# A change to a kernel

A Trainium2 kernel in raw Bass. Each change is traced through the code before it is run; then its result is given, and at the end why.

## The inputs

From the reference program:

~~~python
kernel_name = 'mk_xattn_ffn_d1_seqx_r8_f5a9f1'
~~~

The reference program's inputs, by name, type and shape:

~~~text
x: float32 [16, 256, 128]
ctx_1024: float32 [16, 64, 128]
L0_xattn_Wk: float32 [128, 128]
L0_xattn_Wv: float32 [128, 128]
L0_xattn_bv: float32 [128]
L0_xattn_Wq: float32 [128, 128]
L0_xattn_bq: float32 [128]
L0_xattn_Wo: float32 [128, 128]
L0_xattn_bo: float32 [128]
L0_ffn_Wr: float32 [128, 8]
L0_ffn_br: float32 [8]
L0_ffn_W1: float32 [8, 128, 512]
L0_ffn_b1: float32 [8, 512]
L0_ffn_g1: float32 [8, 512]
L0_ffn_be1: float32 [8, 512]
L0_ffn_W2: float32 [8, 512, 128]
L0_ffn_b2: float32 [8, 128]
L0_ffn_g2: float32 [8, 128]
L0_ffn_be2: float32 [8, 128]
~~~

## The kernel

This version passes the check below. Parts that the changes do not touch are left out, as marked.

~~~python
import concourse.bass as bass
import numpy as np
from concourse import mybir
from contextlib import ExitStack
F32, F16, BF16, U32, I32 = (mybir.dt.float32, mybir.dt.float16, mybir.dt.bfloat16, mybir.dt.uint32,
                            mybir.dt.int32)
ALU = mybir.AluOpType
ACT = mybir.ActivationFunctionType
AX = mybir.AxisListType
class Count:
    def __init__(self, sem):
        self.sem, self.n = sem, 0
# ... lines 13 to 15 left out
def build(nc, A, out):
    P = 128
    B, S, D = A["x"].shape
    KEYS = A["ctx_1024"].shape[1]
    TOKENS = B * S
    TILES = TOKENS // P
    E, _, F = A["L0_ffn_W1"].shape
    K = 2
    FC = F // P
    GT = 4
# ... lines 26 to 28 left out
    CTX_TILES = B * KEYS // P
# ... lines 30 to 46 left out
    assert GT * P == 2 * S and 2 * KEYS == P
    ctx = ExitStack()
    with ctx:
# ... lines 50 to 53 left out
        bank = [ctx.enter_context(nc.psum_tensor(f"bank{i}", [P, 512], F32)) for i in range(8)]
# ... lines 55 to 62 left out
        ones = sb("ones", [P, P])
# ... lines 64 to 97 left out
        kb = sb("kb", [TILES, B, KEYS])
        ident_sc = [wkq[:, :], woT[:, 0:P]]
        minus16 = twos[:, 0:P // 2].bitcast(F16)
        kb_room = sb("kb_room", [P, (TILES - FIRST) * KEYS])
        kb_tile = [sb("kb_tile0", [FIRST, FIRST, KEYS]),
                   kb_room[0:TILES - FIRST, :].rearrange("p (i k) -> p i k", k=KEYS)]
# ... lines 104 to 110 left out
        w1h, w1l, w2h, w2l = ([sb(f"{name}_{c}", [P, E * WS], F16) for c in range(FC)]
# ... lines 112 to 146 left out
        ex = sb("ex", [P, GT, KEYS])
        prob = sb("prob", [P, GT, KEYS])
# ... lines 149 to 191 left out
        s2, vv = ([sb(f"{name}_{n}", [P, 1]) for n in range(4)] for name in ("s2", "vv"))
        sd, rs = ([sb(f"{name}_{n}", [P, 2]) for n in range(4)] for name in ("sd", "rs"))
# ... lines 194 to 258 left out
        def per_key(t):
            return t.rearrange("p (i a) -> p i a", a=1).to_broadcast([P, GT, KEYS])
# ... lines 261 to 452 left out
        def gpsimd(eng):
            eng.memset(ones[:, :], 1.0).then_inc(s_ones, 1)
            eng.wait_ge(s_ones, 1)
            eng.affine_select(out=ident[:, :], in_=ones[:, :], compare_op=ALU.is_equal, fill=0.0, base=0,
# ... lines 457 to 492 left out
            for n in range(2):
                eng.affine_select(out=square_mask[n][:, 1:P + 1], in_=ones[:, :], compare_op=ALU.is_equal, fill=0.0,
# ... lines 495 to 505 left out
            eng.affine_select(out=tri[:, :, :], in_=ones[:, 0:E * E].rearrange("p (a b) -> p a b", a=E),
                              compare_op=ALU.is_ge, fill=0.0, base=0, pattern=[[1, E], [-1, E]],
                              channel_multiplier=0).then_inc(s_const, 1)
            for n in range(2):
                c, first = (FIRST, 0) if n == 0 else (TILES - FIRST, FIRST)
                from_act(eng, f"key_bias{n}")
                for b in range(c // 2):
                    of_tile = kb[0:c, first // 2 + b:first // 2 + b + 1, :].to_broadcast([c, 2, KEYS])
                    t = eng.affine_select(out=kb_tile[n][:, 2 * b:2 * b + 2, :], in_=of_tile, compare_op=ALU.is_equal,
                                          fill=0.0, base=-2 * b, pattern=[[-1, 2], [0, KEYS]], channel_multiplier=1)
# ... lines 516 to 553 left out
                    n = min(E, table.shape[1] - j)
                    eng.load(half_regs[0:n], table[:, j:j + n])
                    rows[:] = [eng.snap(r, min_val=0, max_val=E * REGION + (SPARE - 1) * P) for r in half_regs[0:n]]
                if j >= NW:
                    eng.wait_ge(s_ans[(j - NW) % NZ], answered(j - NW))
                eng.dma_start(words_of[:, j % NW, :], slot_words[bass.ds(rows[j % E], P), D:]).then_inc(s_word[j % NS], 16)
            for j in range(LEAD):
                words(j)
            for p in range(SLOT_TILES + 4):
                if 0 <= p - 4 < SLOT_TILES:
                    answer(p - 4)
                if p + LEAD < SLOT_TILES:
                    words(p + LEAD)
                if p % 3 == 2 and p // 3 < GT:
                    payload_out(GROUPS - 1, 1, p // 3)
        @block.tensor
        def tensor(eng):
            def mm(dst, lhsT, rhs, start=True, stop=True):
                return eng.matmul(dst, lhsT, rhs, start=start, stop=stop)
            def mm_beside(dst, lhsT, rhs, start=False):
                return eng.matmul(dst, lhsT, rhs, start=start, stop=False, skip_group_check=True)
            done = []
            def ctxT(h):
                eng.wait_ge(ld_ctx[h], 16)
                for c in range(4):
                    t = eng.transpose(bank[2 + h][:, c * P:(c + 1) * P], cx[:, h * 4 + c, :], ident[:, :])
                ends(p_setup, PE_SETUP, f"ctxT{h}", done, t)
            def keys(h):
                from_act(eng, "vb" if h else "ctxT0")
                to = bank[7 if h else 4][:, :]
                ends(p_setup, PE_SETUP, f"keys{h}", done, mm(to, wkq[:, :], cxT[:, h * 512:(h + 1) * 512]))
            def key_bias(h):
                from_act(eng, "ctxT1" if h else "key_col")
                ends(p_setup, PE_SETUP, f"key_bias{h}", done,
                     mm(bank[5][0:TILES, :], kb_col[:, :], cxT[:, h * 512:(h + 1) * 512]))
            def sd_rows(n):
                eng.wait_ge(s_sd, n + 1)
                tiles = slice(0, FIRST) if n == 0 else slice(FIRST, TILES)
                if n == 0:
                    from_act(eng, "ctxT0")
                c = tiles.stop - tiles.start
                ends(p_setup, PE_SETUP, f"sdT{n}", done,
                     eng.transpose(bank[2][0:c, 256:256 + P], dev1[:, tiles], ident[:, :]))
            def values(v):
                tiles = range(3 * v, min(3 * v + 3, CTX_TILES))
                from_act(eng, ("vb", "keys1", "values1")[v])
                if v == 2:
                    eng.wait_ge(s_tot, 1)
                to = bank[7 if v == 1 else 6][:, 0:len(tiles) * (D + E)]
                mm(to, ones[0:1, :], repeat(vb_row[:, :], len(tiles)), stop=False)
                for c, n in enumerate(tiles):
                    t = mm(to[:, c * (D + E):(c + 1) * (D + E)], cxT[:, n * P:(n + 1) * P], wvo[:, :], False,
                           n == tiles[-1])
                ends(p_setup, PE_SETUP, f"values{v}", done, t)
            def xT_(g):
                eng.wait_ge(ld_x[g], 16)
                if g >= 1:
                    eng.wait_ge(s_xT, g)
                for i in range(GT):
                    t = eng.transpose(bank[0][:, i * P:(i + 1) * P], x[:, g * GT + i, :], ident[:, :])
                t.then_inc(p_xT, 1)
            def score_bias(g):
                n, first = (0, 0) if g * GT < FIRST else (1, FIRST)
                if g >= 1:
                    eng.wait_ge(s_prob, g)
                if g in (0, FIRST // GT):
                    eng.wait_ge(s_sel, n + 1)
                    from_act(eng, f"sdT{n}")
                mm(bank[1][:, 0:GT * KEYS], sdT[n][:, :],
                   kb_tile[n][:, g * GT - first:(g + 1) * GT - first, :].rearrange("p i k -> p (i k)"), stop=False)
            def score_of(g, tiles):
                eng.wait_ge(s_xT, g + 1)
                for i in tiles:
                    b = 2 * g + i // 2
                    t = mm(bank[1][:, i * KEYS:(i + 1) * KEYS], xT[g % 2][:, i * P:(i + 1) * P],
                           kq[:, b * KEYS:(b + 1) * KEYS], False, i == GT - 1)
                if GT - 1 in tiles:
                    t.then_inc(p_score, 1)
            def skip(g):
                if g >= 1:
# ... lines 634 to 639 stand in the diff
                    eng.wait_ge(s_pT, g)
                for q in range(2):
                    t = eng.transpose(bank[2][:, q * P:(q + 1) * P], prob[:, 2 * q:2 * q + 2, :].rearrange("p b k -> p (b k)"), ident[:, :])
                t.then_inc(p_pT, 1)
            def attend(g):
                eng.wait_ge(s_pT, g + 1)
                for i in range(GT):
                    b, q = i // 2, i % 2
                    rows = slice(b * KEYS, (b + 1) * KEYS)
                    t = mm_beside(attn(b, q), pT[rows, q, :], vo[rows, g, :])
                t.then_inc(p_attn, 1)
            def base_start():
                eng.wait_ge(s_const, 1)
                from_act(eng, "key_bias1")
                mm_beside(base, ones[0:1, :], as_row(region0[0:1, :], GT), True)
            def ranks(g):
                m = mask[g % 2]
                eng.wait_ge(s_mask, g + 1)
                mm_beside(base, below[:, :], m[:, :])
                for d in range(1, GT):
                    t = mm_beside(base[:, d * E:], onesb[:, :], m[:, 0:(GT - d) * E])
                t.then_inc(p_rank, 1)
            def base_next(g):
                m = mask[g % 2]
                eng.wait_ge(s_pos, g + 1)
                mm_beside(base, not_below[:, :], m[:, :])
                for d in range(1, GT):
                    t = mm_beside(base[:, 0:(GT - d) * E], onesb[:, :], m[:, d * E:])
                if g == GROUPS - 1:
                    t.then_inc(p_base, 1)
                else:
                    rows_next(g)
            def rows_next(g):
                m = mask[g % 2]
                n = max(g + 1 - AHEAD, 0)
                for i in range(GT):
                    t = mm_beside(rows_by[:, n * E:], onesb[:, :], as_row(m[:, i * E:(i + 1) * E], LEVELS - 1 - n))
                t.then_inc(p_base, 1)
            def gains():
                eng.wait_ge(ld_gb, 32)
                from_act(eng, "values0")
                ends(p_setup, PE_SETUP, "gains", done,
                     eng.transpose(bank[6][:, 0:2 * NB], gb[:, :], ident[0:2 * NB, 0:2 * NB]))
            def totals():
                eng.wait_ge(s_ss, 2 * FC)
                eng.wait_ge(s_ss3, 1)
                eng.wait_ge(s_rows_, 1)
                mm(bank[6][:, 0:2 * FC + 1], ones[:, :], ss[:, :]).then_inc(p_tot, 1)
            def w_rows(h, part):
                first = h * H * FC
                if part == 0:
                    eng.wait_ge(ld_b2, 16)
                    eng.wait_ge(s_gm, 1)
                    eng.wait_ge(ld_w2[h], 16)
                    if h:
                        from_act(eng, "values1")
                    mm(bank[6 + h][0:2, :], second[:, :], half(b2row, h), stop=False)
                for n in range(first + part * H * FC // 2, first + (part + 1) * H * FC // 2):
                    at_d = (n // FC) % H * D
                    t = mm(bank[6 + h][0:2, at_d:at_d + D], gm[:, n, :], w2f[:, n, :], False,
                           n % (H * FC) == H * FC - 1)
                if part:
                    t.then_inc(p_rows, 1)
            def low_to(k):
                if k == 0:
                    from_act(eng, "values2")
                elif k == 1:
                    eng.wait_ge(s_rows_, 2)
                else:
                    eng.wait_ge(s_low, k - 1)
                return bank[6 + k % 2][:, :]
            def up_low(n):
                to = low_to(n)
                eng.wait_ge(s_w1h, n + 1)
                mm(to, ident_sc[0], unit_in(w1f[:, :], n), stop=False)
                mm(to, minus16, unit(w1h, n), False).then_inc(p_low, 1)
            def down_low(n):
                to = low_to(UP_BY_PE + n)
                eng.wait_ge(s_w2h, n + 1)
                mm(to, ident_sc[1], unit_in(w2_flat, n), stop=False)
                mm(to, minus16, unit(w2h, n), False).then_inc(p_low, 1)
            def places(n):
                eng.wait_ge(s_place, n + 1)
                if n == 0:
                    eng.wait_ge(s_xT, GROUPS)
                else:
                    eng.wait_ge(s_x2, GROUPS)
                to, c = place_bank(n), (WHOLE, N_TAB - WHOLE)[n]
                mm(to[0:1, 0:c], place[0:c, n, 0:1], ident[0:c, 0:c])
                mm(to[0:1, P:P + c // PACK], place[0:c, n, 1:2], digit_of[0:c, 0:c // PACK]).then_inc(p_place, 1)
            eng.wait_ge(s_ones, 1)
            eng.wait_ge(ld_wkq, 48)
            ends(p_setup, PE_SETUP, "wr_mean", done, mm(bank[6][:, 256:256 + E], ones[:, :], wr[:, :]))
            ends(p_setup, PE_SETUP, "wkq", done, mm(bank[0][:, 0:D], WK, WQ))
            eng.wait_ge(s_ident, 1)
            ctxT(0)
            eng.wait_ge(ld_bq, 16)
            ends(p_setup, PE_SETUP, "key_col", done,
                 mm(bank[1][:, 0:TILES], WK, bcol[:, 0:1].to_broadcast([P, TILES])))
            eng.wait_ge(c_wrc, 1)
            eng.wait_ge(ld_wo, 16)
            ends(p_setup, PE_SETUP, "wo", done, mm(bank[6][:, 0:D + E], WO, ident_wr[:, :]))
            eng.wait_ge(c_wkq, 1)
            keys(0)
            key_bias(0)
            xT_(0)
            ctxT(1)
            sd_rows(0)
            from_act(eng, "wo")
            eng.wait_ge(ld_wv, 16)
            mm(bank[7][:, 0:D + E], WV, woT[:, :])
            eng.wait_ge(ld_bvo, 32)
            mm(bank[7][0:1, 256:256 + D + E], bcol[:, 1:2], woT[:, :], stop=False)
            ends(p_setup, PE_SETUP, "wvo", done,
                 mm(bank[7][0:1, 256:256 + D + E], bcol[:, 2:3], ident_wr[:, :], start=False))
            from_act(eng, "keys0")
            score_bias(0)
            score_of(0, range(GT))
            values(0)
            skip(0)
            xT_(1)
            probT(0)
            from_act(eng, "values0")
            attend(0)
            score_bias(1)
            score_of(1, range(GT))
            key_bias(1)
            keys(1)
            gains()
            base_start()
            xT_(2)
# ... lines 771 to 782 stand in the diff
                        score_of(n + 1, range(GT // 2))
                    if n in (3, 6):
                        from_act(eng, f"values{n // 3}")
                    attend(n)
                if n == 1:
                    sd_rows(1)
                    from_act(eng, "keys1")
                if n == 2:
                    ranks(1)
                if n == 1:
                    score_bias(n + 1)
                if n < GROUPS - 1:
                    score_of(n + 1, range(GT // 2 if n > 1 else 0, GT))
                if n > 2:
                    if n == GROUPS:
                        down_low(0)
# ... lines 799 to 804 stand in the diff
                if n < GROUPS - 2:
                    xT_(n + 2)
                if n < GROUPS - 1:
                    skip(n + 1)
                if n == 2:
                    values(1)
                if n == 3:
                    w_rows(0, 0)
                    w_rows(0, 1)
                if n == 4:
                    w_rows(1, 0)
                if n == 5:
                    w_rows(1, 1)
                    values(2)
                if n == 6:
                    up_low(0)
                if n == 7:
                    places(0)
                    up_low(1)
                    up_low(2)
            down_low(2)
            base_next(GROUPS - 1)
            down_low(3)
            places(1)
            eng.wait_ge(s_prob, GROUPS)
            eng.wait_ge(s_pT, GROUPS)
            off = {}
            def up(j):
                hi, lo = (xsT[j % NX][:, n, :] for n in range(2))
                eng.wait_ge(s_row[j % NX], 16 * (j // NX + 1))
                for c in range(FC):
                    dst = psH[j % 3][:, c * P:(c + 1) * P]
                    wh, wl = (chunk(t, j, c) for t in (w1h, w1l))
                    mm(dst, wh, hi, True, False)
                    mm(dst, wh, lo, False, False)
                    t = mm(dst, wl, hi, False, True)
                t.then_inc(p_h, 1)
            def down_hi(j):
                ps = psY[j % 3]
                eng.wait_ge(s_rh, j + 1)
                if j >= 3:
                    eng.wait_ge(s_u, j - 2)
                for c in range(FC):
                    mm_beside(ps[:, 0:D + 1], hl[j % 3][:, c, 0, :], chunk(w2h, j, c, P + 1), c == 0)
                    mm_beside(ps[:, 0:D], hl[j % 3][:, c, 0, :], chunk(w2l, j, c))
            def down_lo(j):
                ps = psY[j % 3]
                eng.wait_ge(s_rl, j + 1)
                for c in range(FC):
                    hi, lo = (hl[j % 3][:, c, n, :] for n in range(2))
                    mm_beside(ps[:, D + 1:D + 1 + 2 * P], hi, hl[j % 3][:, c, :, :])
                    t = mm_beside(ps[:, 0:D + 1], lo, chunk(w2h, j, c, P + 1))
                t.then_inc(p_y, 1)
            def chunk(t, j, c, n=P):
                return t[c][:, bass.ds(off[j], n)]
            def addresses(j):
                e_ = (regs[j // PACK] >> (BITS * (j % PACK) + P.bit_length() - 1)) & (E - 1)
                off[j] = eng.snap(e_ * WS, min_val=0, max_val=(E - 1) * WS)
                for c in range(FC):
                    for t in (w1h, w1l):
                        eng.lower_ap(chunk(t, j, c), for_matmul_weights=True)
                    eng.lower_ap(chunk(w2h, j, c, P + 1))
                    eng.lower_ap(chunk(w2l, j, c))
            def shares_turned():
                eng.wait_ge(s_share, 1)
                for g in range(0, GROUPS, 2):
                    t = eng.transpose(psX[0][0:2 * GT * E, g // 2 * P:(g // 2 + 1) * P],
                                      shares[:, 0, g:g + 2, :, :].rearrange("p g i e -> p (g i e)"), ident[:, :])
                t.then_inc(p_share, 1)
            def offset_sums(g):
                if g == 0:
                    eng.wait_ge(ld_be2, 16 * 2 * GT)
                    eng.wait_ge(s_shareT, 1)
                elif 2 <= g < 5:
                    eng.wait_ge(s_rl, SLOT_TILES - 4 + g)
                elif g >= 5:
                    eng.wait_ge(s_u, SLOT_TILES - 7 + g)
                to = offset_bank(g)[:, :]
                of = slice(g % 2 * GT * E, (g % 2 + 1) * GT * E)
                t = mm(to, partsT[of, g // 2 * P:(g // 2 + 1) * P], be2_diag[of, :], True, g < 2)
                if g >= 2:
                    t = mm(to, ident[:, :], group(x2, g)[:, :, 0:D], False, g not in FIRST_BY_PE)
                if g in FIRST_BY_PE:
                    eng.wait_ge(s_back[g], 16 * K * (GROUPS - 2))
                    t = mm(to, ident[:, :], ya[g][0], False, True)
# ... lines 890 to 914 left out
        def scalar(eng):
# ... lines 916 to 950 left out
            def probs(g):
# ... lines 952 to 954 left out
                for i in range(GT):
                    n, to = g * GT + i, by_place(i)
                    t = eng.activation(ex[:, to, :], bank[1][:, i * KEYS:(i + 1) * KEYS], ACT.Exp, bias=nmax[:, i:i + 1],
# ... lines 958 to 1026 left out
            eng.activation(prob[0:1, 0, 0:1], ones[0:1, 0:1], ACT.Exp).then_inc(c_exp, 1)
# ... lines 1028 to 1144 left out
            eng.activation(y1[:, 0:1], ones[:, 0:1], ACT.Sqrt)
# ... lines 1146 to 1170 left out
        def vector(eng):
# ... lines 1172 to 1226 left out
            def maxima(g):
# ... lines 1228 to 1230 left out
                smx.up(eng.tensor_reduce(smax[:, :], bank[1][:, 0:GT * KEYS].rearrange("p (i k) -> p i k", i=GT),
# ... lines 1232 to 1685 left out
~~~

## The check

Each version is built for the chip and then run in the instruction-level simulator with its race detector on. The run must end, and the outputs must be finite and agree with the reference within bounds. A version can fail by a data race, a semaphore race, a deadlock, NaN or inf, wrong values, a read of memory that it has not written, or a refusal by the build. The simulator fills memory that was never written with NaN and refuses most reads of bytes that still belong to an earlier tile.

## Change 1, to the kernel above

~~~diff
--- before.py
+++ after.py
@@ -634,6 +634,10 @@
                     eng.wait_ge(s_x2, g)
                 for i in range(GT):
                     mm_beside(attn(i // 2, i % 2), xT[g % 2][:, i * P:(i + 1) * P], ident_wr[:, :], i % 2 == 0)
+            ones_b = ones[:, :].bitcast(BF16)
+            def keep(n):
+                for _ in range(n):
+                    mm(bank[1][:, GT * KEYS:], ones_b[:, 0:P], ones_b)
             def probT(g):
                 eng.wait_ge(s_norm, g + 1)
                 if g >= 1:
@@ -771,12 +775,14 @@
             skip(1)
             for n in range(1, GROUPS + 1):
                 if n == 1:
+                    keep(6)
                     ranks(0)
                 if n >= 2:
                     base_next(n - 2)
                 if n == 5:
                     totals()
                 if n < GROUPS:
+                    keep(5)
                     probT(n)
                     if 1 < n < GROUPS - 1:
                         score_bias(n + 1)
@@ -799,6 +805,7 @@
                         down_low(1)
                         eng.wait_ge(s_tab, 1)
                         regs = pack_regs(eng, 0, W_PACKS)
+                    keep(5)
                     ranks(n - 1)
                     if n == GROUPS:
                         rows_next(n - 1)
~~~

### Trace

1. Hunks in order.
 - Hunk 1 adds `ones_b = ones[:, :].bitcast(BF16)` and `keep(n)`: n matmuls into `bank[1][:, GT * KEYS:]`, both operands from `ones_b`, default start and stop, no wait, no increment.
 - Hunk 2 adds `keep(6)` before `ranks(0)` at n = 1, and `keep(5)` before `probT(n)` for n < GROUPS.
 - Hunk 3 adds `keep(5)` before `ranks(n - 1)` inside `if n > 2`.

2. Shapes and operands. `assert GT * P == 2 * S and 2 * KEYS == P` gives KEYS = 64, so GT * KEYS = 256 and the output is columns 256..511 of bank 1: 256 fp32, 1 KiB, inside one 2 KiB bank. `ones` is [128, 128] fp32, so the bitcast is [128, 256] BF16. The stationary operand is [128, 128], the moving one [128, 256], the output [128, 256]. Shapes agree, and both operands are SBUF.

3. Are the bytes written and finite? `eng.memset(ones[:, :], 1.0).then_inc(s_ones, 1)` writes them, and the tensor queue has `eng.wait_ge(s_ones, 1)` before its first matmul. An fp32 1.0 splits into BF16 0.0 and 1.0, so the products are finite. No printed line reads columns 256..511 of bank 1.

4. Does `start=True` in `keep` damage a score sum? The Trainium skill's PSUM page says a first matmul clears the written bits of the whole bank in its quadrants, so a `keep` between `score_bias(g)` and the last `score_of(g)` would lose a partial sum. Before the loop, `score_bias(1)` and `score_of(1, range(GT))` are complete. At n = 1, `keep(6)` and `keep(5)` precede `score_bias(2)`, and `score_of(2, range(0, 4))` follows with no `keep` between.

5. For n = 3, `keep(5)` precedes `probT(3)`. Then come `score_bias(4)`, `score_of(4, range(2))`, `attend(3)`, and `score_of(4, range(2, 4))`, and only then the second `keep(5)`. At n = GROUPS - 1 no further scores are issued, and at n = GROUPS only the `keep` before `ranks` remains. The group is closed each time (`i == GT - 1`), and clearing bits leaves data alone. Values survive.

6. Who else touches bank 1 then? `maxima(g)` on the vector engine reads `bank[1][:, 0:GT * KEYS]`. `probs(g)` on the scalar engine reads `bank[1][:, i * KEYS:(i + 1) * KEYS]`. Both span all four quadrants. The columns are disjoint from those of `keep`, but the bank and quadrants are the same. The PSUM page states that a TensorE write with another engine's read in one bank and quadrant collides even at disjoint columns, and that guarding must be by bank.

7. Is there an order at n = 3? `score_of(4, range(2, 4))` ends in `t.then_inc(p_score, 1)`, the fifth increment, which announces the scores for reading. The next tensor instructions are the five of `keep(5)`, since `down_low` and `pack_regs` are for the last trip. No wait intervenes. The wait that proves the readers finished is `eng.wait_ge(s_prob, g)` in `score_bias(g)`, one trip later for g = 5. `ranks(2)` has its wait on `s_mask` after `keep`, not before it.

8. Does the other site close it? At n = 3, `keep(5)` sits before `probT(3)`, whose `eng.wait_ge(s_norm, g + 1)` is the wait that would follow the softmax of group 3. `base_next(1)` waits `s_pos` for group 1 only, which does not name the probabilities of group 3. At n = 1, `keep(6)` follows `skip(1)` with its `s_x2` wait for the earlier group; whether that orders `maxima(1)` depends on left-out lines.

9. Could the readers be held back instead? They have to run after `p_score`, which fires before `keep`, and `keep` increments nothing. Neither direction is ordered in the lines shown.

10. Deadlock and semaphore counts: `keep` adds no increment or wait, so every threshold is unchanged. Writes of successive `keep` calls share one queue, and matmuls complete in program order.

11. Weighing. Accumulation, shapes, finiteness and semaphores hold. What remains is the unordered PE write into bank 1 against vector and scalar reads of the same bank, met in the loop whatever the schedule. A check that compared only bytes would let it through, since the columns are disjoint. Counting bank conflicts, the forecast is a data race.

Verdict before the run: it fails with a data race (chance of passing: 35 in 100).

### Result

The version failed with a data race.

~~~text
PsumBankConflict: PSUM bank conflict (core 0): PE WRITE(bank1) and the earlier DVE READ(bank1) both use PSUM bank 1, partitions 0-31, and nothing orders them: the earlier instruction is DVE instruction #66 and engine PE is only synchronized with DVE instructions through #56.
Prior Instruction I-9529 : DVE TensorReduce wait:S[exp]>=1 out=[dt.float32@smax_set:[[4, 128], [1, 4]]] in=[dt.float32@bank1_set:[[512, 128], [64, 4], [1, 64]]] op=AluOpType.max axis=AxisListType.X  update:S[chain_max]++1
Current Instruction I-2238 :  PE Matmult out=[dt.float32@bank1_set+256:[[512, 128], [1, 256]]] in=[dt.bfloat16@ones_set:[[256, 128], [1, 256]], dt.bfloat16@ones_set:[[256, 128], [1, 128]]] start_tensor_calc=True stop_tensor_calc=True tile_size=(128, 128) tile_position=(0, 0) 
~~~

## Trying a fix

Step 6 found this kind of fault. The message pairs PE's write at `bank1_set+256` with DVE instruction #66, the `TensorReduce` of `maxima`; PE is synchronized only through #56. Bank 2 suits `keep`: `attend` already waited on `s_pT`. Trip 2 must also wait for the `sdT1` copy.

~~~diff
--- before.py
+++ after.py
@@ -638,5 +638,5 @@
             def keep(n):
                 for _ in range(n):
-                    mm(bank[1][:, GT * KEYS:], ones_b[:, 0:P], ones_b)
+                    mm(bank[2][:, 2 * P:], ones_b[:, 0:P], ones_b)
             def probT(g):
                 eng.wait_ge(s_norm, g + 1)
@@ -783,4 +783,6 @@
                     totals()
                 if n < GROUPS:
+                    if n == 2:
+                        from_act(eng, "sdT1")
                     keep(5)
                     probT(n)
~~~

Each `keep` now follows `attend` of the latest transposed group, so the reader of bank 2 is done and `probT` has not refilled it. The `sdT1` wait protects columns 256 to 383 on trip 2, and later trips inherit it. The new wait stands just before `probT(2)`, which writes the same bank, so a new cycle is unlikely. The risk is a left-out user of bank 2, though an open accumulation there would already suffer from `probT`. Chance of passing: 87 in 100.

The patched version passed the check.

The pass confirms that bank 2 is ordered for every `keep`; the patched version was not run on a chip. All the filler matmuls stay. "Trip 2 must also wait" is not shown: it guesses at left-out lines. `score_bias` already has `from_act(eng, f"sdT{n}")`, and if `FIRST // GT` is 2, that wait precedes trip 2. The added wait is then more order than needed.

## Why change 1 failed

The deciding rule, in the message and on the Trainium skill's PSUM page, counts bank and quadrant, not address. Before the change, the next loop write to bank 1 stood in `score_bias`, behind `eng.wait_ge(s_prob, g)`. A chip is exposed too: the page measured PE writes overlapping VectorE reads as a collision error with wrong reads, even at disjoint columns. This kernel on a chip: not run.

The trace in hindsight. Step 6 decided it, and it holds. So do the counts: GT * KEYS = 4 * 64 = 256, and `score_of(4, ...)` makes the fifth `p_score` increment.

Step 7 worked the n = 3 site. The reported pair names no trip; its wait on `exp` for a count of 1 makes `maxima(1)` against `keep(6)` at n = 1 likely, the site that step 8 left open. If so, the waits before `keep(6)`, `skip(1)`'s among them, do not cover `maxima(1)`. In that case the n = 3 site was not reported by the run. Nor was the scalar reader `probs(g)` of step 6; the patched version moves `keep` out of that bank, away from both readers.

To carry over. When filler matmuls are put into spare columns of a PSUM bank, check that every other engine's access to that bank and quadrant is ordered against them, either finished by a wait before them or itself waiting for them to complete; disjoint columns do not help, and a bank whose reader the queue has already waited for is the safer place.
